# A change to a kernel

A Trainium2 kernel in raw Bass. Each change is traced through the code before it is run; then its result is given, and at the end why.

## The kernel

This version passes the check below. Parts that the changes do not touch are left out, as marked.

~~~python
import math
from contextlib import ExitStack
import concourse.bass as bass
from concourse import mybir
ALU = mybir.AluOpType
ACT = mybir.ActivationFunctionType
F32 = mybir.dt.float32
U8 = mybir.dt.uint8
AX = mybir.AxisListType
P = 128
EPS = 1e-5
BLOCK = 16
GROW = 1.0 + 2.0 ** -23
MIXES = ["w", "k", "v", "r", "g"]
VECS = ["ln1_w", "ln2_w", "x_maa", "w_maa", "k_maa", "v_maa", "r_maa", "g_maa", "time_decay", "time_first",
        "gn_w", "gn_b", "ck_maa", "cr_maa"]
PE, DVE, AC, POOL = "PE", "DVE", "ACT", "POOL"
# ... lines 18 to 174 left out
        mf.3; -4/1 yt; -3/2 cv; -2/0 mf.2; -3/1 lna.tm; -4/3 lna.cm; -3/1 mix; -4/3 cmix; -2/0 mf.4 tot; -3/1 mf.0 mf.1 mf.3
        mf.2 mf.4; -2/0 st.0; -3/1 tot st.0; -2/0 st.1 gnb yt; -4/3 cv; -2/2 lna.cm cmix; -1/0 lna.in lna.tm; -5/4 dn; -1/0
        mix; -4/4 lna.out; -3/1 st.1 gnb; -4/4 lna.ffn; -1/0 mf.0 mf.1 mf.3; -3/1 yt; -1/0 mf.2; -2/2 cv; -3/3 lna.cm; -2/1
        lna.tm mix; -3/3 cmix; -1/0 mf.4 tot; -2/1 mf.0 mf.1 mf.3 mf.2 mf.4; -1/0 st.0; -2/1 tot; -1/0 st.1 gnb yt; -3/3 cv;
        -2/1 st.0; -1/2 lna.cm cmix; -4/4 dn; -3/4 lna.out; -2/1 st.1 gnb; -3/4 lna.ffn; -2/1 yt; -1/2 cv; -2/3 lna.cm; -1/1
        lna.tm mix; -2/3 cmix; -1/1 mf.0 mf.1 mf.3 mf.2 mf.4 tot st.0; -2/3 cv; -3/4 dn; -2/4 lna.out; -1/1 st.1; -2/4
        lna.ffn; -1/1 gnb yt; -1/3 lna.cm cmix cv; -2/4 dn; -1/4 lna.out lna.ffn dn""",
}
def schedule(L, NC, LEVELS, KH):
    streams = []
    for l in range(L):
        s = [("lna", "in"), ("lnb", "in"), ("h0", 0)] if l == 0 else []
        s += [("lna", f"tm{l}"), ("lnb", f"tm{l}"), ("turn", f"tm{l}"), ("mix", l)]
        s += [("mf", (l, f)) for f in (0, 1, 3, 2)]
        s += [("pw1", l), ("pk", l), ("pr", l), ("pw2", l), ("mf", (l, 4)), ("tot", l)]
        s += [("pv", l), ("sc", (l, 1))]
        for n in range(1, LEVELS // 2 + 1):
            s += [("lev", (l, n)), ("rs", (l, n))] + ([("pg", l)] if n == 1 else [])
            s += [("sc", (l, n + 1))] if n < LEVELS // 2 else []
            s += ([("cp", (l, 0))] if n == 1 else []) + [("cp", (l, n)), ("cq", (l, n))]
        s += [("kt", l), ("so", l), ("st", (l, 0)), ("ov", l), ("st", (l, 1)), ("gna", l), ("gnb", l), ("yt", l), ("wo", l)]
        streams.append(s)
    for l in range(L):
        s = [("lna", f"cm{l}"), ("lnb", f"cm{l}"), ("turn", f"cm{l}"), ("cmix", l)]
        s += [("ck", (l, j)) for j in range(3)]
        streams.append(s + [("cr", l), ("cv", l)])
    s = [("lna", "out"), ("lnb", "out"), ("x2", 0), ("lna", "ffn"), ("lnb", "ffn"), ("hf", 0), ("qa", "x"), ("qc", "x"), ("xt", 0)]
    for c in range(NC):
        s += [("gu", (c, u)) for u in range(KH)]
        s += [("qa", c), ("qc", c), ("ht", c)]
    streams.append(s + [("dn", 0)])
    streams.append([("mods", 0), ("centre", 0), ("norm", 0), ("abs", 0), ("grid", 0), ("centre", 1), ("norm", 1), ("abs", 1),
                    ("grid", 1), ("norm", 2), ("abs", 2), ("grid", 2)])
    streams.append([("wt", (g, n)) for g in range(3) for n in range(3 if g == 2 else KH)])
    streams.append([("warm", n) for n in range(len(WARM))])
    return streams
def stage_name(kind, arg):
    if kind in ("lna", "lnb", "turn"):
        return f"{kind}.{arg.rstrip('01')}"
    if kind in ("mf", "lev", "sc", "rs", "cp", "cq", "ck", "st"):
        return f"{kind}.{arg[1]}"
    if kind in ("centre", "norm", "abs", "grid", "warm"):
        return f"{kind}.{arg}"
    if kind == "wt":
        return f"wt.{arg[0]}.{arg[1]}"
    return {"gu": lambda: f"gu.{arg[0]}.{arg[1]}", "qa": lambda: f"qa.{arg}",
            "qc": lambda: f"qc.{arg}", "ht": lambda: f"ht.{arg}"}.get(kind, lambda: kind)()
def orders(streams):
    named = {(b, stage_name(*stage)): stage for b, stages in enumerate(streams) for stage in stages}
    found = {}
    for engine, text in ORDER.items():
        found[engine] = []
        for group in text.split(";"):
            head, _, names = group.strip().partition(" ")
            for name in names.split():
                b, lag = (int(x) for x in head.split("/"))
                found[engine].append((b, *named[b, name], lag))
    return found
def listed(streams, text, N):
    named = {(b, stage_name(*stage)): stage for b, stages in enumerate(streams) for stage in stages}
    found = []
    for group in text.split(";"):
        head, _, names = group.strip().partition(" ")
        for name in names.split():
            i, b = (int(x) for x in head.split("/"))
            found.append((i % N, b, *named[b, name]))
    return found
MIX_PSUM = {("turn.tm", "x"): "B", ("mix", "m"): "C", ("mf.0", "m"): "A", ("mf.1", "m"): "B", ("mf.3", "m"): "C", ("pw1", "d"): "A",
            ("pk", "k"): "B", ("pr", "r"): "C", ("pw2", "w"): "AB", ("lev.1", "a"): "AB",
            ("pv", "v"): "C", ("lev.2", "a"): "AB", ("lev.3", "a"): "AB", ("pg", "g"): "C",
            ("kt", "k"): "C", ("so", "s"): "C", ("so", "o"): "AB", ("yt", "y"): "C",
            ("wo", "o"): "A"}
SHARED_PSUM = [("mf.2", "m"), ("so", "t"), ("turn.cm", "x"), ("ck.0", "k"), ("ck.1", "k"), ("ck.2", "k"), ("cr", "r"), ("cv", "v"), ("xt", "x"), ("dn", "o")]
SHARED_PSUM += [(f"gu.{c}.{u}", use) for c in range(2) for u in range(2) for use in "gu"] + [(f"ht.{c}", use) for c in range(2) for use in "ab"]
SECOND = """0 mf.2 m; 1 so t; 2 ck.2 k; 3 ck.0 k; 3 ck.1 k; 3 ck.2 k; 3 cv v; 4 dn o; 4 gu.0.0 g; 4 gu.0.1 g; 4 gu.1.0 g; 4 gu.1.1
    u; 4 ht.0 a; 4 ht.1 b"""
SECOND = {" ".join(x.split()) for x in SECOND.split(";")}
EVENTS = {
    "ln_stats": (["lna"], 2), "ln_mv": (["lna"], 2), "ln_var": (["lna"], 1), "ln_rstd": (["lna"], 1), "ln_xn": (["lnb"], 2),
    "h_done": (["h0", "hf"], 2), "x2_done": (["x2"], 2),
    "carried": (["turn"], 1), "shifted": (["mix", "cmix"], 1), "xxx": (["mix"], 1), "tanh": (["mix"], 1), "mixed": (["mf"], 1),
    "decay_in": (["pw2"], 1), "decay": (["pw2"], 1), "gate_sig": (["pg"], 1), "ru": (["pr"], 1), "tots": (["tot"], 6),
    "scaled": (["sc"], 1), "halves": (["sc"], 2), "rescaled": (["rs"], 1), "khalf": (["kt"], 1),
    "copied": (["cp"], 1), "state_decayed": (["st"], 1),
    "gn_sq": (["gna"], 1), "gn_ssq": (["gna"], 1), "gn_var": (["gna"], 1), "gn_rstd": (["gnb"], 1), "gated": (["yt"], 1),
    "cm_in": (["cmix"], 2), "relu2": (["ck"], 1), "cm_sig": (["cr"], 1), "cm_done": (["cv"], 1),
    "q_amax": (["qa"], 1), "q_scale": (["qa"], 1), "q_over": (["qa"], 1), "q_recip": (["qa"], 1), "q_norm": (["qa"], 1),
    "q_neg": (["qa"], 1), "q_abs": (["qa"], 1), "q_sum": (["qc"], 1), "q_grid": (["qc"], 1), "q_out": (["qc"], 1),
    "ffn_sig": (["gu"], 1), "y_done": (["dn"], 1),
}
def adaln_rwkv_fp4_kernel(nc, a, out):
    B, T, D = a["L0_attn_x"].shape
    L, _, E5 = a["L0_attn_tm_w1"].shape
    E = E5 // 5
    ED = a["L0_attn_td_w1"].shape[2]
    _, H, HS = a["L0_attn_time_decay"].shape
    FF = a["L0_attn_cWk"].shape[2]
    I = a["L0_ffn_w_gate"].shape[0]
    KC = D // P
    HP = P // HS
    NC = B
    TT = NC * P
    N = T // P
    FT = FF // P
    IT = -(-I // P)
    LAST = I - (IT - 1) * P
    KH = 2
    IH = I // KH
    LEVELS = (P // 2).bit_length() - 1
    HH = P // 2
    NB = D // BLOCK
    IB = I // BLOCK
    W = NC * D
    SCHED = schedule(L, NC, LEVELS, KH)
    PLACES = orders(SCHED)
    CHAN, FFN = L, 2 * L
    BANKS = [[0, 1, 2], [3, 4, 5]]
    SHARED = [6, 7]
    RUN = {engine: listed(SCHED, HEAD[engine], N)
           + [(t - lag, b, kind, arg) for t in range(HEAD_BLOCKS, N - TAIL_BLOCKS) for b, kind, arg, lag in places if 0 <= t - lag < N]
           + listed(SCHED, TAIL[engine], N) for engine, places in PLACES.items()}
    MIXED_BEFORE, mixed = {}, {CHAN: 0, CHAN + 1: 0}
    for i, b, kind, arg in RUN[POOL]:
        if kind == "cv":
            mixed[b] += 1
        elif kind == "cmix":
            MIXED_BEFORE[i, b] = mixed[2 * CHAN + 1 - b]
    BASE, TOTAL = {}, {}
    for b, stages in enumerate(SCHED):
        for name, (kinds, m) in EVENTS.items():
            n = 0
            for kind, arg in stages:
                if kind in kinds:
                    BASE[name, b, kind, arg] = n
                    n += m
            if n:
                TOTAL[name, b] = n
    HOME, PLAN, BEFORE = {}, {}, {}
    uses, last = [0] * 8, [(k, 1) for k in range(8)]
    for b, kind, arg, _ in PLACES[PE]:
        for stage, use in SHARED_PSUM:
            if stage == stage_name(kind, arg):
                HOME[b, kind, arg, use] = (SHARED[f"{b} {stage} {use}" in SECOND],)
        for (stage, use), letters in MIX_PSUM.items():
# ... lines 319 to 338 left out
    with ExitStack() as ctx:
# ... lines 340 to 361 left out
        rows = sb("rows", [P, B, 6, D])
        ident = sb("ident", [P, P])
        masks = sb("masks", [P, LEVELS, NC * KC * HH // 2], U8)
        dmask = sb("dmask", [P, NC * KC, HH], U8)
# ... lines 366 to 379 left out
        mixin = each("mixin", [P, 3, KC, TT])
        lora = each("lora", [P, 2, TT])
        dec = each("dec", [P, 2, W])
        bonus = each("bonus", [P, NC * KC * 2, 3 * HH // 2])
        tok = each("tok", [P, 3, W])
        att = each("att", [P, HP, NC * KC, HH])
        S = each("S", [P, 2, KC, NC, HS])
        ffn_work = sb("ffn_work", [P, 5 * I + KC * TT + IT * TT])
# ... lines 388 to 403 left out
        hqT = ffn_work[:, 5 * I + W:5 * I + W + IT * TT].rearrange("p (j t) -> p j t", j=IT)
# ... lines 405 to 417 left out
        o_nrm = [flat(mixin[b][:, 2]) for b in range(L)]
        o_T = [mixin[b][:, 0] for b in range(L)]
# ... lines 420 to 428 left out
        def heads(ap):
            return ap.rearrange("p (h e) -> p h e", e=HS)
# ... lines 431 to 438 left out
        ps_all = ctx.enter_context(nc.psum_tensor("ps_all", [P, 8, 512], F32))
# ... lines 440 to 449 left out
        def col(name, l, k):
            n = (VECS.index(name) * L + l) * KC + k
            return vcol[:, n:n + 1]
        def bank(b, kind, arg, use, n=0):
            return ps[HOME[b, kind, arg, use][n]]
        def banks(b, kind, arg, use):
            ks = HOME[b, kind, arg, use]
            return ps_all[:, ks[0]:ks[-1] + 1, :]
        def hands(i, l):
            return (hand_even, hand[0])[i % 2] if l == 0 else hand[1]
        def after(eng, i, name, b, kind, arg, k=None):
# ... lines 461 to 473 left out
        def full_of(b, kind, arg, use):
            return full[HOME[b, kind, arg, use][0]]
# ... lines 476 to 511 left out
        def quant_abs(act, n, norm, magic, wait, sig):
            wait(act, "q_norm", 1)
            act.activation(magic[:, 0:n], norm[:, 0:n], ACT.Abs, scale=2.0 ** 22).then_inc(sig["q_abs"], 1)
# ... lines 515 to 599 left out
        def _(pool):
            pool.memset(raw[:, (IT - 1) * D:IT * D], 0.0).then_inc(su_pool, 1)
            pool.memset(ident[:, :], 0.0).then_inc(su_pool, 1)
# ... lines 603 to 605 left out
            pool.affine_select(out=ident[:, :], in_=ident[:, :], compare_op=ALU.not_equal, fill=1.0, base=0,
# ... lines 607 to 620 left out
            for q in range(2):
                p, t = slice(q * HH, (q + 1) * HH), slice(q * HH // 2, (q + 1) * HH // 2)
                for n in range(NC * KC):
                    pool.tensor_copy(masks[p, :, n * HH // 2:(n + 1) * HH // 2], fmasks[p, :, t]).then_inc(su_pool, 1)
                    pool.tensor_copy(dmask[p, n, :], ident[p, q * HH:(q + 1) * HH]).then_inc(su_pool, 1)
# ... lines 626 to 641 left out
            def shift(i, b, kind, l, stage):
# ... lines 643 to 646 left out
            def mix(i, b, l):
                shift(i, b, "tm", l, "mix")
            def cmix(i, b, l):
                if MIXED_BEFORE[i, b]:
                    pool.wait_ge(ev["cm_done"][2 * CHAN + 1 - b], MIXED_BEFORE[i, b])
                shift(i, b, "cm", l, "cmix")
# ... lines 653 to 664 left out
            def st(i, b, lh):
# ... lines 666 to 673 left out
                pool.tensor_tensor(Sdec[b].rearrange("p (g e) -> p g e", e=HS), S[b][:, half].rearrange("p k c e -> p (k c) e"),
                                   t.unsqueeze(2).broadcast_to([P, KC * NC, HS]), ALU.mult).then_inc(ev["state_decayed"][b], 1)
# ... lines 676 to 678 left out
            def yt(i, b, l):
                emptied(pool, i, b, "pg", l, "g")
                emptied(pool, i, b, "yt", l, "y")
                pool.tensor_tensor(o_T[b], o_T[b], gg[b][:, :, :], ALU.mult).then_inc(ev["gated"][b], 1)
# ... lines 683 to 696 left out
        def _(act):
# ... lines 698 to 709 left out
            def weights_move(i, b, gn):
                g, n = gn
                for j, k in enumerate(SHARED if g < 2 else SHARED[n % 2:n % 2 + 1]):
                    filled(act, 0, "weights", g, n, k)
                    if g < 2:
                        t = slice(512 * j, min(512 * (j + 1), I))
                        ins = act.activation((gateT, upT)[g][:, n, t], ps[k][:, 0:t.stop - t.start], ACT.Copy)
                    else:
                        for r in range(2):
                            new = slice(0 if 2 * n + r < IT - 1 else P - LAST, P)
                            ins = act.activation(downT[new, 2 * n + r, :], ps[k][new, r * D:(r + 1) * D], ACT.Copy)
                    ins.then_inc(free[k], 1)
            def turn(i, b, s):
# ... lines 723 to 727 left out
                for k in range(KC):
                    ins = act.activation(h[:, k, :, 1:P + 1], bank(b, "turn", s, "x")[:, k * TT:(k + 1) * TT].rearrange("p (c t) -> p c t", t=P), ACT.Copy,
                                         scale=col("ln1_w" if kind == "tm" else "ln2_w", l, k))
                ins.then_inc(free_of(b, "turn", s, "x"), 1)
            def mix(i, b, l):
                filled(act, i, b, "mix", l, "m")
                m = bank(b, "mix", l, "m")
                act.activation(lora[b][:, 0, :], m[:, 0:TT], ACT.Tanh).then_inc(ev["tanh"][b], 1)
                act.activation(lora[b][:, 1, 0:P], m[:, TT:TT + P], ACT.Tanh).then_inc(free_of(b, "mix", l, "m"), 1)
            def pw1(i, b, l):
                filled(act, i, b, "pw1", l, "d")
                act.activation(decay_h[b], bank(b, "pw1", l, "d")[:, 0:P], ACT.Tanh).then_inc(free_of(b, "pw1", l, "d"), 1)
            def move(kind, use, dst, func):
                def step(i, b, arg):
                    filled(act, i, b, kind, arg, use)
                    act.activation(dst(b, arg), bank(b, kind, arg, use)[:, :], func).then_inc(free_of(b, kind, arg, use), 1)
                return step
            def pk(i, b, l):
                filled(act, i, b, "pk", l, "k")
                act.activation(flat(kk[b]), bank(b, "pk", l, "k")[:, :], ACT.Copy).then_inc(free_of(b, "pk", l, "k"), 1)
            def pr(i, b, l):
                filled(act, i, b, "pr", l, "r")
                act.activation(flat(rr[b]), bank(b, "pr", l, "r")[:, :], ACT.Sigmoid).then_inc(free_of(b, "pr", l, "r"), 1)
                emptied(act, i, b, "pr", l, "r")
                if i > 0:
                    after(act, i - 1, "gated", b, "yt", l)
                for k in range(KC):
                    act.activation(bonus[b][:, k * 2 * NC:(k + 1) * 2 * NC, 0:HH], rr[b][:, k, :].rearrange("p (g t) -> p g t", t=HH), ACT.Copy,
                                   scale=col("time_first", l, k))
                odd = flat(rr[b]).rearrange("p (g t two) -> p g t two", two=2, t=HH // 2)[:, :, :, 1]
                act.activation(bonus[b][:, :, HH:3 * HH // 2], odd, ACT.Copy).then_inc(ev["ru"][b], 1)
            def pg(i, b, l):
                filled(act, i, b, "pg", l, "g")
                act.activation(sig[b], bank(b, "pg", l, "g")[:, :], ACT.Sigmoid).then_inc(ev["gate_sig"][b], 1)
            def pw2(i, b, l):
                filled(act, i, b, "pw2", l, "w")
                for k in range(KC):
                    ins = act.activation(rows_of(e1[b][:, k, :]), banks(b, "pw2", l, "w")[:, :, k * P:(k + 1) * P], ACT.Exp,
                                         bias=col("time_decay", l, k))
                ins.then_inc(ev["decay_in"][b], 1)
                after(act, i, "decay_in", b, "pw2", l)
                act.activation(wdec[b], flat(e1[b]), ACT.Exp, scale=-1.0).then_inc(ev["decay"][b], 1)
            def kt(i, b, l):
                filled(act, i, b, "kt", l, "k")
                act.activation(ktok[b][:, 0:D], bank(b, "kt", l, "k")[:, 0:D], ACT.Copy).then_inc(ev["khalf"][b], 1)
                act.activation(ktok[b][:, D:W], bank(b, "kt", l, "k")[:, D:W], ACT.Copy).then_inc(free_of(b, "kt", l, "k"), 1)
            def ck(i, b, lj):
                r = flat(relu[lj[1]])
                filled(act, i, b, "ck", lj, "k")
                act.activation(r, bank(b, "ck", lj, "k")[:, :], ACT.Relu).then_inc(free_of(b, "ck", lj, "k"), 1)
                emptied(act, i, b, "ck", lj, "k")
                act.activation(r, r, ACT.Square).then_inc(ev["relu2"][b], 1)
            def sc(i, b, ln):
                l, n = ln
                half = 1 << (2 * n - 2)
                old, new = (rk_sets[b][(n + x) % 2] for x in (1, 0))
                if n == 1:
                    after(act, i, "ru", b, "pr", l)
                    filled(act, i, b, "pv", l, "v")
                else:
                    after(act, i, "rescaled", b, "rs", (l, n - 1))
                for a in range(2):
                    to, of = (flat(x[:, a]).rearrange("p (m two h) -> p m two h", two=2, h=half)[:, :, a, :] for x in (new, old))
                    act.activation(to, of, ACT.Copy).then_inc(ev["halves"][b], 1)
            def gna(i, b, l):
                filled(act, i, b, "so", l, "o")
                act.activation(o_sq[b].rearrange("p (e n) -> p e n", e=HP), banks(b, "so", l, "o")[:, :, 0:W // HP], ACT.Square)\
# ... lines 795 to 807 stand in the diff
            def gu(i, b, cu):
                filled(act, i, b, "gu", cu, "g")
                act.activation(q_s[:, cu[1] * IH:(cu[1] + 1) * IH], bank(b, "gu", cu, "g")[:, 0:IH], ACT.Sigmoid)\
                    .then_inc(ev["ffn_sig"][b], 1)
            def ht(i, b, c):
                t = slice(c * P, (c + 1) * P)
                filled(act, i, b, "ht", c, "a")
                act.activation(hqT[:, 0:4, t], bank(b, "ht", c, "a")[:, :].rearrange("p (j t) -> p j t", t=P), ACT.Copy)\
                    .then_inc(free_of(b, "ht", c, "a"), 1)
                filled(act, i, b, "ht", c, "b")
                act.activation(hqT[:, 4:IT, t], bank(b, "ht", c, "b")[:, 0:(IT - 4) * P].rearrange("p (j t) -> p j t", t=P), ACT.Copy)\
                    .then_inc(free_of(b, "ht", c, "b"), 1)
            steps = {"turn": turn, "mix": mix, "pw1": pw1, "pk": pk, "pr": pr,
                     "pv": move("pv", "v", lambda b, _: vv[b], ACT.Copy),
                     "pg": pg, "pw2": pw2, "sc": sc, "kt": kt, "gna": gna, "yt": yt,
                     "ck": ck,
                     "cr": move("cr", "r", lambda b, _: cm_r, ACT.Sigmoid),
                     "xt": move("xt", "x", lambda b, _: flat(xqT), ACT.Copy), "qa": qa, "gu": gu, "ht": ht,
                     "abs": weights_abs, "wt": weights_move}
            turns(act, RUN[AC], steps)
        @block.vector
        def _(v):
            v.wait_ge(su_act, 1)
            v.wait_ge(c_loaded, 16)
            v.tensor_tensor(csilu[:, :], vcol[:, NV:NV + B * KC], csig[:, :], ALU.mult).then_inc(su_dve, 1)
            v.wait_ge(su_dve, CSILU)
            v.wait_ge(consts, 1)
            for b in range(B):
                for k in range(KC):
                    v.tensor_scalar(csilu_row[b][k], ident[:, :], 0.0, csilu[:, b * KC + k:b * KC + k + 1], ALU.mult, ALU.add)\
                        .then_inc(su_dve, 1)
            def mod(b, n):
                return ps[mod_bank(b, n // 2)][:, n % 2 * D:(n % 2 + 1) * D]
            def first_rows():
                v.wait_ge(su_pe, 1)
                for b in range(B):
                    v.tensor_scalar(rows[:, b, 1, :], mod(b, 1), 1.0, None, ALU.add).then_inc(mod_step, 1)
                    v.tensor_copy(rows[:, b, 0, :], mod(b, 0)).then_inc(mod_step, 1)
                v.wait_ge(su_pe, 2)
                v.tensor_copy(vcol[:, 0:NV], ps[0][:, 0:NV]).then_inc(su_dve, 1)
                v.wait_ge(su_dve, VCOL)
                v.wait_ge(mod_step, MOD_FIRST)
                for k in BANKS[0] + SHARED[1:]:
                    v.sem_inc(free[k], 1)
            def mods(i, b_, _):
                v.wait_ge(su_pe, 3)
                v.wait_ge(lnout_loaded, 16)
                for b in range(B):
                    sign, size = ((x2, xn[1])[b][:, n, :] for n in range(2))
                    done = MOD_FIRST + b * MOD_EACH
                    v.tensor_copy(rows[:, b, 3, :], mod(b, 3)).then_inc(mod_step, 1)
                    v.tensor_scalar(rows[:, b, 4, :], mod(b, 4), 1.0, None, ALU.add).then_inc(mod_step, 1)
                    for n in (2, 5):
                        v.tensor_scalar(sign, mod(b, n), 0.0, 2.0, ALU.is_ge, ALU.mult).then_inc(mod_step, 1)
                        v.tensor_scalar(size, mod(b, n), -1.0, 0.25, ALU.mult, ALU.max).then_inc(mod_step, 1)
                        v.wait_ge(mod_step, done + (4 if n == 2 else 9))
                        v.tensor_tensor(size, mod(b, n), size, ALU.max).then_inc(mod_step, 1)
                        v.wait_ge(mod_step, done + (5 if n == 2 else 10))
                        v.scalar_tensor_tensor(rows[:, b, n, :], sign, -1.0, size, ALU.add, ALU.mult).then_inc(mod_step, 1)
                        if n == 2:
                            v.wait_ge(mod_step, done + 6)
                            v.tensor_tensor(rows[:, b, n, :], rows[:, b, n, :], lnout, ALU.mult).then_inc(mod_step, 1)
                v.wait_ge(mod_step, MOD_ALL)
                for k in BANKS[1] + SHARED[:1]:
                    v.sem_inc(free[k], 1)
            def centre(i, b, l):
                v.wait_ge(att_loaded[l], 16 * 5)
                of_heads = wv[:, l, :, :].rearrange("p k (h e) -> p (k h) e", e=HS)
# ... lines 876 to 878 left out
                v.tensor_scalar(total, total, -1.0 / HS, None, ALU.mult).then_inc(wv_step, 1)
                v.wait_ge(wv_step, 3 * l + 2)
                v.tensor_tensor(of_heads, of_heads, total.unsqueeze(2).broadcast_to([P, KC * H, HS]), ALU.add).then_inc(wv_step, 1)
# ... lines 882 to 909 left out
            def lnb(i, b, s):
# ... lines 911 to 914 left out
                if s in scaled:
                    if s == "out" and i > 0:
                        after(v, i - 1, "y_done", FFN, "dn", 0)
                    for c in range(NC):
                        v.scalar_tensor_tensor(xn[b][:, c, :], src[:, c, :], mv[b][:, c, 0:1], rows[:, c, scaled[s], :], ALU.subtract, ALU.mult)\
# ... lines 920 to 925 left out
            def shift_rows(i, b, s, dst, shift, event):
                after(v, i, "ln_rstd", b, "lna", s)
                after(v, i, "ln_xn", b, "lnb", s)
                for c in range(NC):
                    v.scalar_tensor_tensor(dst[:, c, :], xn[b][:, c, :], rstd[b][:, c:c + 1], shift[:, c, :], ALU.mult, ALU.add)\
                        .then_inc(ev[event][b], 1)
            def h0(i, b, _):
                shift_rows(i, b, "in", xin, rows[:, :, 0, :], "h_done")
# ... lines 934 to 937 left out
            def hf(i, b, _):
                shift_rows(i, b, "ffn", xn[b], rows[:, :, 3, :], "h_done")
            def lerp(b, dst, name, kind, l):
                for k in range(KC):
                    ins = v.scalar_tensor_tensor(rows_of(dst[:, k, :]), rows_of(sx[b][:, k, :]), col(name, l, k), hT[kind, l][:, k, :, 1:P + 1],
# ... lines 943 to 947 left out
            def mf(i, b, lf):
# ... lines 949 to 955 left out
                for k in range(KC):
                    if f == 4:
                        m = banks(b, "pw2", l, "w")[:, :, D + k * P:D + (k + 1) * P]
                    else:
                        m = bank(b, "mf", lf, "m")[:, k * TT:(k + 1) * TT].rearrange("p (c t) -> p c t", c=NC)
                    ins = v.scalar_tensor_tensor(rows_of(mixes(b, f)[:, k, :]), m, col(f"{MIXES[f]}_maa", l, k), rows_of(sx[b][:, k, :]),
                                                 ALU.add, ALU.mult)
                ins.then_inc(free_of(b, *(("pw2", l, "w") if f == 4 else ("mf", lf, "m"))), 1)
            def pg(i, b, l):
                after(v, i, "gate_sig", b, "pg", l)
                v.tensor_tensor(flat(gg[b]), bank(b, "pg", l, "g")[:, :], sig[b], ALU.mult).then_inc(free_of(b, "pg", l, "g"), 1)
            def scale(b, j, old, new):
                half = 1 << (j - 1)
                t = decays(b, j).rearrange("p (n a) -> p a n", a=2)
                to, of = (x.rearrange("p a k t -> p (a k t)")[:, half:2 * W - half].rearrange("p (a m) -> p a m", a=2) for x in (new, old))
                if half == 1:
                    to, of = to[:, :, 0::2], of[:, :, 0::2]
                else:
                    to, of = (x.rearrange("p a (m h) -> p a m h", h=half)[:, :, 0::2, :] for x in (to, of))
                    t = t.unsqueeze(3).broadcast_to([P, 2, W // 2 // half, half])
                return v.tensor_tensor(to, of, t, ALU.mult)
            def sc(i, b, ln):
# ... lines 978 to 985 left out
                scale(b, 2 * n - 1, rk_sets[b][(n + 1) % 2], rk_sets[b][n % 2]).then_inc(ev["scaled"][b], 1)
            def rs(i, b, ln):
# ... lines 988 to 990 left out
                scale(b, 2 * n, rk_sets[b][n % 2], rk_sets[b][n % 2]).then_inc(ev["rescaled"][b], 1)
            def masked(b, ln, j):
                half = 1 << (j - 1)
                a, mask = banks(b, "lev", ln, "a"), masks[:, j - 1, :]
                if j == 1:
                    data = a[:, :, 0:NC * KC * 3 * HH // 2].rearrange("p e (g m) -> p e g m", m=3 * HH // 2)[:, :, :, HH:3 * HH // 2]
                    odd = att[b][:, :, :, 1::2]
                    mask = mask.rearrange("p (g t) -> p g t", t=HH // 2).unsqueeze(1).broadcast_to([P, HP, NC * KC, HH // 2])
                else:
                    at = level_at(j)
                    data = a[:, :, at:at + NC * KC * HH // 2].rearrange("p e (n h) -> p e n h", h=half)
                    odd = att[b][:, :, :, :].rearrange("p e g t -> p e (g t)").rearrange("p e (n two h) -> p e n two h", two=2, h=half)[:, :, :, 1, :]
                    mask = mask.rearrange("p (n h) -> p n h", h=half).unsqueeze(1).broadcast_to([P, HP, NC * KC * HH // 2 // half, half])
                return v.copy_predicated(odd, mask, data)
            def cp(i, b, ln):
                l, n = ln
                if not n:
                    own = banks(b, "lev", (l, 1), "a")[:, :, 0:NC * KC * 3 * HH // 2].rearrange("p e (g m) -> p e g m", m=3 * HH // 2)[:, :, :, 0:HH]
                    v.copy_predicated(att[b][:, :, :, :], dmask[:, :, :].unsqueeze(1).broadcast_to([P, HP, NC * KC, HH]), own).then_inc(ev["copied"][b], 1)
# ... lines 1010 to 1019 left out
            def st(i, b, lh):
# ... lines 1021 to 1026 left out
                v.tensor_tensor(S[b][:, 1 - half].rearrange("p k c e -> p (k c e)"), Sdec[b], bank(b, "so", l, use)[:, 0:W // 2], ALU.add)\
                    .then_inc(free_of(b, "so", l, use), 1)
            def gna(i, b, l):
# ... lines 1030 to 1032 left out
                v.tensor_scalar(gvar[b][:, :], gsum[b][:, :], 1.0 / HS, EPS, ALU.mult, ALU.add).then_inc(ev["gn_var"][b], 1)
            def gnb(i, b, l):
                after(v, i, "gn_rstd", b, "gnb", l)
                v.tensor_tensor(o_nrm[b].rearrange("p (g e s) -> p e g s", e=HP, s=HS),
                                banks(b, "so", l, "o")[:, :, 0:W // HP].rearrange("p e (g s) -> p e g s", s=HS),
                                grstd[b][:, :].rearrange("p (e g) -> p e g", e=HP).unsqueeze(3).broadcast_to([P, HP, NC * KC, HS]), ALU.mult)\
                    .then_inc(free_of(b, "so", l, "o"), 1)
            def wo_(i, b, l):
# ... lines 1041 to 1043 left out
                v.tensor_tensor(flat(xres[l]), flat((xin, hands(i, 0))[l]), bank(b, "wo", l, "o")[:, :], ALU.add).then_inc(free_of(b, "wo", l, "o"), 1)
# ... lines 1045 to 1048 left out
            def cv(i, b, l):
                emptied(v, i, b, "cr", l, "r")
                filled(v, i, b, "cv", l, "v")
                v.tensor_tensor(cm_r, bank(b, "cv", l, "v")[:, :], cm_r, ALU.mult).then_inc(free_of(b, "cv", l, "v"), 1)
# ... lines 1053 to 1061 left out
            def gu(i, b, cu):
                s = slice(cu[1] * IH, (cu[1] + 1) * IH)
                after(v, i, "ffn_sig", b, "gu", cu)
                v.tensor_tensor(ffn_h[:, s], bank(b, "gu", cu, "g")[:, 0:IH], q_s[:, s], ALU.mult).then_inc(free_of(b, "gu", cu, "g"), 1)
                filled(v, i, b, "gu", cu, "u")
                emptied(v, i, b, "gu", cu, "g")
                v.tensor_tensor(ffn_h[:, s], ffn_h[:, s], bank(b, "gu", cu, "u")[:, 0:IH], ALU.mult).then_inc(free_of(b, "gu", cu, "u"), 1)
            def dn(i, b, _):
                filled(v, i, b, "dn", 0, "o")
                v.tensor_tensor(xn[b][:, :, :], bank(b, "dn", 0, "o")[:, :].rearrange("p (c d) -> p c d", d=D),
                                rows[:, :, 5, :], ALU.mult).then_inc(free_of(b, "dn", 0, "o"), 1)
# ... lines 1073 to 1077 left out
        def _(pe):
# ... lines 1079 to 1089 left out
            pe.transpose(ps[0][:, 0:NV], vrows, ident[0:NV, 0:NV]).then_inc(su_pe, 1)
# ... lines 1091 to 1098 left out
            def weights_turn(i, b, gn):
                g, n = gn
                pe.wait_ge(suq["q_out"], g + 1)
                if g < 2:
                    for k in SHARED:
                        fill(pe, 0, "weights", g, n, k)
                        for j in range(4) if k == SHARED[0] else range(4, IT):
                            m = P if j < IT - 1 else LAST
                            ins = pe.transpose(ps[k][:, j % 4 * P:j % 4 * P + m], su_out[g][0:m, j * D + n * P:j * D + (n + 1) * P], ident[0:m, 0:m])
                        ins.then_inc(full[k], 1)
                else:
                    k = SHARED[n % 2]
                    fill(pe, 0, "weights", g, n, k)
                    for j in (2 * n, 2 * n + 1):
                        for h in range(KC):
                            ins = pe.transpose(ps[k][:, j % 2 * D + h * P:j % 2 * D + (h + 1) * P], su_out[g][:, h * I + inner(j):h * I + inner(j) + P], ident[:, :])
                    ins.then_inc(full[k], 1)
            def warm(i, b, n):
# ... lines 1117 to 1119 left out
                for _ in range(count):
                    pe.matmul(ps[k][:, 0:P], ident[:, :], ident[:, :], start=True, stop=True)
            def turn_tiles(i, b, kind, arg, use, src):
                for k in range(KC):
                    for c in range(NC):
                        ins = pe.transpose(bank(b, kind, arg, use)[:, k * TT + c * P:k * TT + (c + 1) * P],
                                           src[:, c * D + k * P:c * D + (k + 1) * P], ident[:, :])
                ins.then_inc(full_of(b, kind, arg, use), 1)
            def channels_first(i, b, kind, arg, use, w, x):
                for m in range(KC):
                    for k in range(KC):
                        ins = pe.matmul(bank(b, kind, arg, use)[:, m * TT:(m + 1) * TT], w[:, k, m * P:(m + 1) * P], x[:, k, :],
                                        start=(k == 0), stop=(k == KC - 1))
                ins.then_inc(full_of(b, kind, arg, use), 1)
            def tokens_first(i, b, kind, arg, use, w, x):
                for c in range(NC):
                    for k in range(KC):
                        ins = pe.matmul(bank(b, kind, arg, use)[:, c * D:(c + 1) * D], x[:, k, c * P:(c + 1) * P], w[:, k, :],
                                        start=(k == 0), stop=(k == KC - 1))
                ins.then_inc(full_of(b, kind, arg, use), 1)
            def turn(i, b, s):
                fill(pe, i, b, "turn", s, "x")
                after(pe, i, "ln_xn", b, "lnb", s)
                turn_tiles(i, b, "turn", s, "x", flat(xn[b]))
            def mix(i, b, l):
# ... lines 1145 to 1148 left out
                m = bank(b, "mix", l, "m")
                for k in range(KC):
                    pe.matmul(m[:, 0:TT], tm_w1[:, l, k, 0:P], mixes(b, 4)[:, k, :], start=(k == 0), stop=(k == KC - 1))
                for k in range(KC):
                    for r in range(P // E):
                        c = r // 2
                        ins = pe.matmul(m[r * E:(r + 1) * E, TT:TT + P], tm_w1[:, l, k, P:P + E], mixes(b, 4)[:, k, c * P:(c + 1) * P],
                                        start=(k == 0), stop=(k == KC - 1))
                ins.then_inc(full_of(b, "mix", l, "m"), 1)
            def mf(i, b, lf):
# ... lines 1159 to 1162 left out
                for k in range(KC):
                    ins = pe.matmul(bank(b, "mf", lf, "m")[:, k * TT:(k + 1) * TT], tm_w2a[f * E:(f + 1) * E, l, k * P:(k + 1) * P],
                                    lora[b][f * E:(f + 1) * E, 0, :], start=True, stop=True)
                ins.then_inc(full_of(b, "mf", lf, "m"), 1)
            def pw1(i, b, l):
                fill(pe, i, b, "pw1", l, "d")
                after(pe, i, "mixed", b, "mf", (l, 0))
                for k in range(KC):
                    for c in range(NC):
                        ins = pe.matmul(bank(b, "pw1", l, "d")[c * ED:(c + 1) * ED, 0:P], td_w1[:, l, k, :], mixes(b, 0)[:, k, c * P:(c + 1) * P],
                                        start=(k == 0), stop=(k == KC - 1))
                ins.then_inc(full_of(b, "pw1", l, "d"), 1)
# ... lines 1175 to 1194 left out
            def pw2(i, b, l):
                fill(pe, i, b, "pw2", l, "w")
                emptied(pe, i, b, "pw1", l, "d")
                for at, weights, x in ((0, td_w2, decay_h[b]), (D, tm_w2b, lora[b][:, 1, 0:P])):
                    for m in range(KC):
                        for g, c in TILES:
                            p, n = slice(c * ED, (c + 1) * ED), m * P + g * HS
                            ins = pe.matmul(bank(b, "pw2", l, "w", c)[g * HS:(g + 1) * HS, at + m * P:at + (m + 1) * P], weights[p, l, n:n + HS], x[p, :],
                                            start=True, stop=True)
                ins.then_inc(full_of(b, "pw2", l, "w"), 1)
            TILES = [(0, 0), (1, 1), (0, 1), (1, 0)]
            def lev(i, b, ln):
# ... lines 1207 to 1213 left out
                for j in (2 * n - 1, 2 * n):
                    half = 1 << (j - 1)
                    r, k_ = (rk_sets[b][(n + j) % 2][:, x] for x in range(2))
                    rows = max(HH - half, HH // 2 + 2)
                    for c in range(NC):
                        for k in range(KC):
                            for e, q in TILES:
                                p, t, g = slice(e * HS, (e + 1) * HS), slice(c * P + q * HH, c * P + (q + 1) * HH), c * KC + k
                                a = bank(b, "lev", ln, "a", e)
                                if j == 1:
                                    ins = pe.matmul(a[q * HH:(q + 1) * HH, g * 3 * HH // 2:(g + 1) * 3 * HH // 2], k_[p, k, t],
                                                    bonus[b][p, (k * NC + c) * 2 + q, :], start=True, stop=True)
                                    continue
                                at = level_at(j) + g * HH // 2
                                odd = r[p, k, t].rearrange("p (n two h) -> p n two h", two=2, h=half)[:, :, 1, :]
                                ins = pe.matmul(a[q * HH:q * HH + rows, at:at + HH // 2].rearrange("p (n h) -> p n h", h=half),
                                                k_[p, k, t.start:t.start + rows], odd, start=True, stop=True)
                ins.then_inc(full_of(b, "lev", ln, "a"), 1)
            def swapped(e, q):
                n = (e + q) % 2
                return slice(n * HH, (n + 1) * HH)
            def kt(i, b, l):
                fill(pe, i, b, "kt", l, "k")
                after(pe, i, "rescaled", b, "rs", (l, LEVELS // 2))
                for c in range(NC):
                    for k in range(KC):
                        ins = pe.transpose(bank(b, "kt", l, "k")[:, c * D + k * P:c * D + (k + 1) * P], k_last[b][:, k, c * P:(c + 1) * P], ident[:, :])
                ins.then_inc(full_of(b, "kt", l, "k"), 1)
            def so(i, b, l):
                for use in "ost":
                    fill(pe, i, b, "so", l, use)
                after(pe, i, "khalf", b, "kt", l)
                pe.sem_inc(pe_passed, 1)
                def state(half, c, k, e):
                    rows, n, s = slice(half * HH, (half + 1) * HH), (k * NC + c) * HS, c * D + (k * HP + e) * HS
                    return pe.matmul(bank(b, "so", l, "st"[half])[e * HS:(e + 1) * HS, n:n + HS], ktok[b][rows, s:s + HS], vv[b][rows, s:s + HS],
                                     start=True, stop=True)
                def inside(q, c, k, e):
                    rows, n, s = slice(q * HH, (q + 1) * HH), (c * KC + k) * HS, c * D + (k * HP + e) * HS
                    return pe.matmul(bank(b, "so", l, "o", e)[swapped(e, q), n:n + HS], att[b][rows, e, c * KC + k, :], vv[b][rows, s:s + HS],
                                     start=(c == 0 and k == 0), stop=False, skip_group_check=True)
                for half in range(2):
                    for c in range(NC):
                        if c and not half:
                            emptied(pe, i, b, "kt", l, "k")
                        for k in range(KC):
                            for e in range(HP):
                                if not half:
                                    ins = state(0, c, k, e)
                                    inside(1, c, k, e)
                                else:
                                    inside(0, c, k, e)
                                    ins = state(1, c, k, 1 - e)
                    ins.then_inc(full_of(b, "so", l, "st"[half]), 1)
            def ov(i, b, l):
                emptied(pe, i, b, "so", l, "s")
                filled(pe, i, b, "so", l, "t")
                pe.sem_inc(pe_passed, 1)
                for c in range(NC):
                    for k in range(KC):
                        for e, x in TILES:
                            q = (e + x) % 2
                            p, t, n = slice(e * HS, (e + 1) * HS), c * P + q * HH, (c * KC + k) * HS
                            ins = pe.matmul(bank(b, "so", l, "o", e)[swapped(e, q), n:n + HS], r_last[b][p, k, t:t + HH], S[b][p, q, k, c, :],
                                            start=False, stop=(c == NC - 1 and k == KC - 1), skip_group_check=True)
                ins.then_inc(full_of(b, "so", l, "o"), 1)
# ... lines 1280 to 1286 stand in the diff
                tokens_first(i, b, "wo", l, "o", wo[:, l], o_T[b])
            def ck(i, b, lj):
                l, j = lj
                if first(i):
                    pe.wait_ge(chan_loaded[l], 16 * 3)
                fill(pe, i, b, "ck", lj, "k")
                if j == 0:
                    after(pe, i, "cm_in", b, "cmix", l, 1)
                for m in range(2):
                    for k in range(KC):
                        n = (2 * j + m) * P
                        ins = pe.matmul(bank(b, "ck", lj, "k")[:, m * TT:(m + 1) * TT], cwk[:, l, k, n:n + P], k_in[:, k, :],
                                        start=(k == 0), stop=(k == KC - 1))
                ins.then_inc(full_of(b, "ck", lj, "k"), 1)
            def cr(i, b, l):
                fill(pe, i, b, "cr", l, "r")
                after(pe, i, "cm_in", b, "cmix", l, 2)
                tokens_first(i, b, "cr", l, "r", cwr[:, l], r_in)
            def cv(i, b, l):
                fill(pe, i, b, "cv", l, "v")
                after(pe, i, "relu2", b, "ck", (l, 2))
                for c in range(NC):
                    for t in range(FT):
                        ins = pe.matmul(bank(b, "cv", l, "v")[:, c * D:(c + 1) * D], relu[t // 2][:, t % 2, c * P:(c + 1) * P], cwv[:, l, t, :],
                                        start=(t == 0), stop=(t == FT - 1))
                ins.then_inc(full_of(b, "cv", l, "v"), 1)
            def xt(i, b, _):
                if first(i):
                    for n in (1, 2):
                        emptied(pe, 0, "weights", 2, n, SHARED[n % 2])
                fill(pe, i, b, "xt", 0, "x")
                after(pe, i, "q_out", b, "qc", "x")
                turn_tiles(i, b, "xt", 0, "x", xq)
            def gu(i, b, cu):
                c, u = cu
                for use, w in (("g", gateT), ("u", upT)):
                    fill(pe, i, b, "gu", cu, use)
                    if cu == (0, 0) and use == "g":
                        emptied(pe, i, b, "xt", 0, "x")
                    for k in range(KC):
                        ins = pe.matmul(bank(b, "gu", cu, use)[:, 0:IH], xqT[:, k, c * P:(c + 1) * P], w[:, k, u * IH:(u + 1) * IH],
                                        start=(k == 0), stop=(k == KC - 1))
                    ins.then_inc(full_of(b, "gu", cu, use), 1)
            def ht(i, b, c):
                for use, js in (("a", range(4)), ("b", range(4, IT))):
                    fill(pe, i, b, "ht", c, use)
                    if use == "a":
                        after(pe, i, "q_out", b, "qc", c)
                    for j in js:
                        ins = pe.transpose(bank(b, "ht", c, use)[:, j % 4 * P:(j % 4 + 1) * P], q_out[:, inner(j):inner(j) + P], ident[:, :])
                    ins.then_inc(full_of(b, "ht", c, use), 1)
            def dn(i, b, _):
                fill(pe, i, b, "dn", 0, "o")
                emptied(pe, i, b, "ht", 1, "b")
                for c in range(NC):
                    for j in range(IT):
                        ins = pe.matmul(bank(b, "dn", 0, "o")[:, c * D:(c + 1) * D], hqT[:, j, c * P:(c + 1) * P], downT[:, j, :],
                                        start=(j == 0), stop=(j == IT - 1))
                ins.then_inc(full_of(b, "dn", 0, "o"), 1)
            steps = {"turn": turn, "mix": mix, "mf": mf, "pw1": pw1, "pk": pk, "pr": pr, "pv": pv, "pg": pg, "pw2": pw2,
                     "lev": lev, "kt": kt, "so": so, "ov": ov, "yt": yt, "wo": wo_, "ck": ck, "cr": cr, "cv": cv, "xt": xt, "gu": gu,
                     "ht": ht, "dn": dn, "mods": mods, "wt": weights_turn, "warm": warm}
            turns(pe, RUN[PE], steps)
_OUTS = [((2, 4096, 256), "float32")]
def kernel(**inputs):
    import numpy as _np
    import concourse.bacc as _bacc
# ... lines 1354 to 1366 left out
~~~

## The check

Each version is built for the chip and then run in the instruction-level simulator with its race detector on. The run must end, and the outputs must be finite and agree with the reference within bounds. A version can fail by a data race, a semaphore race, a deadlock, NaN or inf, wrong values, a read of memory that it has not written, or a refusal by the build. The simulator fills memory that was never written with NaN and refuses most reads of bytes that still belong to an earlier tile.

## Change 1, to the kernel above

~~~diff
--- before.py
+++ after.py
@@ -795,13 +795,9 @@
                     .then_inc(ev["gn_sq"][b], 1)
             def yt(i, b, l):
                 filled(act, i, b, "yt", l, "y")
-                lower, upper = slice(0, HS), slice(HS, P)
                 for k in range(KC):
-                    w, shift, y = col("gn_w", l, k), col("gn_b", l, k), bank(b, "yt", l, "y")[:, k * TT:(k + 1) * TT]
-                    act.activation(o_T[b][lower, k, :], y[lower, :], ACT.Identity, bias=shift[lower, :], scale=w[lower, :])
-                    for q in range(2):
-                        to, of = (x[upper, :].rearrange("p (c q t) -> p c q t", c=NC, q=2) for x in (o_T[b][:, k, :], y))
-                        ins = act.activation(to[:, :, q, :], of[:, :, 1 - q, :], ACT.Identity, bias=shift[upper, :], scale=w[upper, :])
+                    ins = act.activation(o_T[b][:, k, :], bank(b, "yt", l, "y")[:, k * TT:(k + 1) * TT], ACT.Identity,
+                                         bias=col("gn_b", l, k), scale=col("gn_w", l, k))
                 ins.then_inc(free_of(b, "yt", l, "y"), 1)
             def qa(i, b, arg):
                 quant_abs(act, W if arg == "x" else I, q_norm, q_magic, q_wait(i, arg), q_sig)
@@ -1280,7 +1276,13 @@
             def yt(i, b, l):
                 fill(pe, i, b, "yt", l, "y")
                 emptied(pe, i, b, "so", l, "o")
-                turn_tiles(i, b, "yt", l, "y", o_nrm[b])
+                for c in range(NC):
+                    for k in range(KC):
+                        for e, q in TILES:
+                            rows, s, t = slice(q * HH, (q + 1) * HH), c * D + (k * HP + e) * HS, k * TT + c * P + swapped(e, q).start
+                            ins = pe.matmul(bank(b, "yt", l, "y")[e * HS:(e + 1) * HS, t:t + HH], o_nrm[b][rows, s:s + HS], ident[rows, rows],
+                                            start=True, stop=True)
+                ins.then_inc(full_of(b, "yt", l, "y"), 1)
             def wo_(i, b, l):
                 fill(pe, i, b, "wo", l, "o")
                 after(pe, i, "gated", b, "yt", l)
~~~

### Trace

1. The diff by hunk. Hunk 1 (ACT `yt`): six activations (per k: one on the lower half, two on the upper half with token halves exchanged) become two full-partition activations; they read the PSUM bank of `("yt","y")`, write `o_T[b]` in SBUF, and keep one increment of `free_of(b, "yt", l, "y")`. Hunk 2 (PE `yt`): `turn_tiles(...)`, four 128x128 transposes, becomes sixteen 64x64 matmuls against `ident[rows, rows]`; they read `o_nrm[b]`, write the same bank, and increment the same `full` semaphore once.

2. Sizes. D=256 and T=4096 follow from `_OUTS`, and NC=B=2. P=128, so KC=2, TT=256, HH=64, W=512. Slices such as `[e*HS:(e+1)*HS]` over HP heads, and `state` writing two 64-row blocks, fit HS=64, HP=2. `MIX_PSUM` gives `("yt","y"): "C"`, one letter, so `bank(b,"yt",l,"y")` is a single 2 KiB bank of 512 fp32.

3. Is the new index arithmetic right? `gnb` writes `o_nrm` at free index `(g*HP+e)*HS+s` with g=c*KC+k, that is c*256+k*128+e*64. The new `s = c*D + (k*HP+e)*HS` gives the same: c=0,k=0,e=0 → 0; c=0,k=1,e=1 → 192; c=1,k=1,e=1 → 448, ending at 512. The contents match.

4. Are the token halves right? `inside(q,...)` puts token half q of head e on rows `swapped(e,q)`. Head 0: half q on rows q*64. Head 1: half 0 on rows 64-127, half 1 on rows 0-63. The new matmul reads physical rows q and writes columns at `swapped(e,q).start`: (e=0,q=0) → 0; (1,1) → 0; (0,1) → 64; (1,0) → 64. For (1,1), rows 64-127 hold half 0 and go to column 0. For (1,0), rows 0-63 hold half 1 and go to column 64. So y is in plain token order on all partitions, and the exchange on ACT is rightly gone. Values close as correct.

5. Matmul shapes. `lhsT` is `o_nrm[b][rows, s:s+64]`, K=64 and M=64; `rhs` is `ident[rows, rows]`, a 64x64 identity block, since the diagonal block has ones. Both start at partition q*64, and output partitions start at e*64; both are allowed tile positions. Column t runs from 0 to 256+128+64=448, ending at 512, inside the bank. Every one of the 128x512 elements is written once: per (c,k), two heads times two halves. No element is read unwritten.

6. ACT hunk. The two activations cover columns 0-255 and 256-511 with all 128 partitions; `col(...)` is [128,1]. The removed lines hold no wait, and `filled` still precedes. The increment remains on the last activation, one per stage, so `free` counts do not shift. Pool `yt` multiplies `o_T[b]` after `emptied(pool, i, b, "yt", l, "y")`, as before. On PE, `full_of` also still gets one increment, from the sixteenth matmul. The Trainium skill states in its TensorE page that matmuls start and end in program order, so that one increment covers all sixteen. This closes.

7. Does `start=True` damage a neighbour? Each `start=True` clears `has_written` bits over the bank in the quadrants written, not data, and no group here accumulates across matmuls. Two matmuls in one quadrant use disjoint columns. No value is lost.

8. Which array tiles write this bank? The row tile is set by where `rows` starts, so by q; the column tile by e. The loop is `for e, q in TILES` with `TILES = [(0, 0), (1, 1), (0, 1), (1, 0)]`. For c=0,k=0: first row tile 0, partitions 0-63, columns 0-63; second row tile 1, partitions 64-127, columns 0-63; third row tile 1, partitions 0-63, columns 64-127; fourth row tile 0, partitions 64-127, columns 64-127. All four go to one bank. For k=1 the same at columns 256-383. The last trip, c=1,k=1, is the same at columns 384-511.

9. Can two row tiles be in that bank at once? The third matmul follows the first by two places, from row tile 1 against row tile 0, both on partitions 0-63. The fourth against the second is the same on partitions 64-127. The loop has no wait. The Trainium skill's PSUM page says different row tiles cannot access one bank at once, that software must keep them apart, and that measured writes from different row tiles into one bank and quadrant raise the collision error. Its TensorE page says matmuls in distinct row groups run concurrently, starting about 4 ns apart. In-order start and end therefore does not separate them.

10. Does something in the existing code separate them? `fill` and `emptied(pe, i, b, "so", l, "o")` stand before the loop and order nothing inside it. By contrast, `pw2` writes `bank(..., c)` with c its row tile, `lev` writes `bank(..., e)` with e its row tile: one bank per row tile.

11. `so` and `ov` as a comparison. In `so`, `inside(1, ...)` then `inside(0, ...)` use row tiles 1 and 0 in one bank, but on different quadrants through `swapped`. In `ov`, the row tile is e; in bank o0, partitions 64-127 were written by row tile 1 in `so` and now by row tile 0. There `filled(pe, i, b, "so", l, "t")` makes PE wait for its own last matmul first. The new loop makes that kind of change of row tile in a quadrant twice per (c,k), with no such wait.

12. Weighing. Indices, halves, counts and consumer waits hold, so values and deadlock are unlikely to be the failure. The unclosed place is the third matmul against the first, and the fourth against the second, in bank C: same bank and quadrant, different row tiles, nothing ordering them, in every `yt` stage. The forecast is a PSUM bank conflict, reported as a data race; the remaining doubt is whether the detector treats row tiles of one engine so.

Verdict before the run: it fails with a data race (chance of passing: 12 in 100).

### Result

The version failed with a data race.

~~~text
PsumBankConflict: PSUM bank conflict (core 0): PE WRITE(ps_all) and the earlier PE WRITE(ps_all) both use PSUM bank 2, partitions 0-31, and nothing orders them: the earlier instruction is PE instruction #220 and engine PE is only synchronized with PE instructions through #219. PSUM collision: two Tensor Engine matmuls from different row tiles (stationary operands at SBUF partitions 0 and 64, tiling mode 64x64) write the same PSUM bank quadrant (partitions 0-63 and 0-63) without ordering. The PE array runs different row tiles of one tiling mode concurrently; on trn2 this is NRT error 1004 (PSUM_COLLISION) at 4 or more fp32 columns per matmul and silently wrong sums at 1-2 columns.
Prior Instruction I-19352 :  PE Matmult wait:S[bank_free0]>=8 out=[dt.float32@ps_all_set+1024:[[4096, 64], [1, 64]]] in=[dt.float32@ident_set:[[128, 64], [1, 64]], dt.float32@mixin0_set+1024:[[1536, 64], [1, 64]]] start_tensor_calc=True stop_tensor_calc=True tile_size=(64, 64) tile_position=(0, 0) 
Current Instruction I-19354 :  PE Matmult out=[dt.float32@ps_all_set+1088:[[4096, 64], [1, 64]]] in=[dt.float32@ident_set+8256:[[128, 64], [1, 64]], dt.float32@mixin0_set+99328:[[1536, 64], [1, 64]]] start_tensor_calc=True stop_tensor_calc=True tile_size=(64, 64) tile_position=(64, 0) 
~~~

## Trying a fix

Step 9 found it: I-19352 (row tile 0, ps_all_set+1024) and I-19354 (row tile 64, +1088) share bank 2's quadrants unordered. The repair must give every matmul one row tile; contracting all 128 partitions against `ident[:, rows]` does so, keeping one bank and token order.

~~~diff
--- before.py
+++ after.py
@@ -1281,5 +1281,5 @@
                         for e, q in TILES:
                             rows, s, t = slice(q * HH, (q + 1) * HH), c * D + (k * HP + e) * HS, k * TT + c * P + swapped(e, q).start
-                            ins = pe.matmul(bank(b, "yt", l, "y")[e * HS:(e + 1) * HS, t:t + HH], o_nrm[b][rows, s:s + HS], ident[rows, rows],
+                            ins = pe.matmul(bank(b, "yt", l, "y")[e * HS:(e + 1) * HS, t:t + HH], o_nrm[b][:, s:s + HS], ident[:, rows],
                                             start=True, stop=True)
                 ins.then_inc(full_of(b, "yt", l, "y"), 1)
~~~

Both operands now start at partition 0 and span K=128, so only the column tile varies, on disjoint partitions. `ident[:, rows]` is zero outside `rows`, so the other half adds zero and the values stand. `emptied(pe, i, b, "so", l, "o")` already covers the whole `o_nrm[b]` tile. Counts do not move. `pw1` likely runs this 128-by-64 shape already. The remaining risk is a second fault hidden behind the first. Chance of passing: 91 in 100.

The patched version passed the check.

The run confirms that one row tile for all sixteen matmuls removes the conflict and that the outputs agree; the patched version was not run on a chip. The patch cures the fault without a wait and keeps the ACT simplification. It gives up the 64-row contraction and any overlap of row tiles. "must give every matmul one row tile" is too strong: a separate bank for each row tile in a quadrant would also do. That `pw1` uses this shape rests on an `ED` that is not printed, and that the wait covers `o_nrm[b]` rests on the body of `emptied`, which is left out. The zeros of `ident[:, rows]` cancel the other half only where that half is finite; `gnb` writes the whole tile in one instruction.

## Why change 1 failed

By the Trainium skill's PSUM page and the message, different row tiles of one tiling mode must not write one bank and quadrant unordered. Full 128-row transposes in `turn_tiles` gave the passing kernel one row tile. The fault is real on a chip: both sources give an error at such widths. The AWS guide quoted there excepts no separate quadrants; with one row tile, the patched loop meets that stricter wording too.

The trace in hindsight. The forecast was right, by the real cause. Steps 8 and 9 decided it: they named the third matmul against the first. Step 11's "twice per (c,k)" holds within a group but leaves out the switches between groups. Each half of the partitions also switches back there, so there are 2 x 4 switches within groups and 2 x 3 between them, 14 in all. Step 2's HS=64 was inferred from the slices, since the input shapes are not printed, and the 64-wide operands in the message confirm it. Step 12's doubt is settled: the detector does tell row tiles of one engine apart, by bank and quadrant.

To carry over. When matmuls contract over fewer than all 128 partitions, as when full-array transposes are split, list for each the row tile (operand start partition), the bank and the output quadrants. Two row tiles of one tiling mode in one bank and quadrant need separate banks or quadrants, or an ordering wait or an explicit drain, whatever columns they use; contracting over all 128 partitions against a slice of the identity avoids the second row tile altogether.
